# A change to a kernel

A Trainium2 kernel in raw Bass. Each change is traced through the code before it is run; then its result is given, and at the end why.

## The inputs

From the reference program:

~~~python
kernel_name = 'mk_conv_preact_d2_conv_nchw64_r2_24f79a'
~~~

The reference program's inputs, by name, type and shape:

~~~text
x: float32 [32, 32, 56, 56]
L0_conv_w: float32 [32, 32, 3, 3]
L0_conv_gamma: float32 [32]
L0_conv_beta: float32 [32]
L0_conv_bn_mean: float32 [32]
L0_conv_bn_var: float32 [32]
L1_conv_wp_a: float32 [18, 32, 3, 3]
L1_conv_bp_a: float32 [18]
L1_conv_wc_a: float32 [32, 32, 3, 3]
L1_conv_w1_a: float32 [32, 32, 1, 1]
L1_conv_b1_a: float32 [32]
L1_conv_wp_p: float32 [18, 32, 3, 3]
L1_conv_bp_p: float32 [18]
L1_conv_wc_p: float32 [32, 32, 3, 3]
L1_conv_w1_p: float32 [32, 32, 1, 1]
L1_conv_b1_p: float32 [32]
L1_conv_w0: float32 [32, 32, 5, 5]
L1_conv_b0: float32 [32]
~~~

## The kernel

This version passes the check below. Parts that the changes do not touch are left out, as marked.

~~~python
import numpy as np
import concourse.bass as bass
from concourse import mybir
from contextlib import ExitStack
F32 = mybir.dt.float32
BF16 = mybir.dt.bfloat16
U32 = mybir.dt.uint32
ALU = mybir.AluOpType
ACT = mybir.ActivationFunctionType
AX = mybir.AxisListType
B, C, H, W = 32, 32, 56, 56
KW = W // 2 + 1
IMG = H * W
TAPS = 9
NB = 2
QB = 4
NQ = B // QB
# ... lines 18 to 24 stand in the diff
NK = NB * T
SLOTS = 6
NU = NK // SLOTS
# ... lines 28 to 33 stand in the diff
CELL = 4 * C
CG = 4
NG = C // CG
# ... lines 37 to 42 stand in the diff
MAGIC = float(2 ** 23)
PI = float(np.pi)
TWO_PI_HI = 6.28125
TWO_PI_LO = float(2 * np.pi - 6.28125)
# ... lines 47 to 60 stand in the diff
    x1_d = nc.dram_tensor("x1_d", (B * C, IMG), F32, kind="Internal").ap()
    xg_d = nc.dram_tensor("xg_d", (B, C, H, W), F32, kind="Internal").ap()
    table_d = nc.dram_tensor("table_d", (2 * NB * QB * CELLS, CELL), F32, kind="Internal").ap()
    off_d = nc.dram_tensor("off_d", (NB, 128 * T, OFF), F32, kind="Internal").ap()
    point_d = nc.dram_tensor("point_d", (NB, B * H, ROW), F32, kind="Internal").ap()
    def_d = nc.dram_tensor("def_d", (NB, 128 * T * C), F32, kind="Internal").ap()
    table_v = table_d.rearrange("(s x y) k -> s x y k", s=2 * NB * QB, x=TX)
    ctx = ExitStack()
    with ctx:
        def sb(name, shape, dt=F32):
            return ctx.enter_context(nc.sbuf_tensor(name, shape, dt))
        def sem(name):
            return ctx.enter_context(nc.semaphore(name))
# ... lines 74 to 77 left out
        ident = sb("ident", [128, 128])
        base = sb("base", [128, T, OFF])
# ... lines 80 to 90 stand in the diff
        bn_bias = sb("bn_bias", [128, 1])
        small = sb("small", [128, 16])
        stats = sb("stats", [128, 7, 6])
        ones = sb("ones", [128, 128])
        gath = sb("gath", [128, SLOTS, TAPS * CELL])
        idx_slot = sb("idx_slot", [128, SLOTS, TAPS], U32)
        idx_all = sb("idx_all", [128, NK, TAPS], U32)
        wgt = sb("wgt", [128, NK, TAPS, 4])
# ... lines 99 to 105 stand in the diff
            def take(parts, n):
                at[0] += n
# ... lines 108 to 114 stand in the diff
        l_q = take(128, (H + 2) * (W + 2) // 2).bitcast(BF16).rearrange("p (h w) -> p h w", h=H + 2)
# ... lines 116 to 138 stand in the diff
        ps_xt = [ctx.enter_context(nc.psum_tensor(f"ps_xt{i}", [128, 512], F32)) for i in range(HALF)]
        ps_def = ctx.enter_context(nc.psum_tensor("ps_def", [128, 512], F32))
        consts_in = sem("consts_in")
        setup_out = sem("setup_out")
        zeros_ready = sem("zeros_ready")
        turn = [sem("pool_turn"), sem("dve_turn")]
        zeroed = sem("zeroed")
        setup_dve = sem("setup_dve")
        setup_act = sem("setup_act")
        setup_sum = sem("setup_sum")
        stage_open = sem("stage_open")
        front_full = [sem(f"front_full{i}") for i in range(2)]
        front_free = [sem(f"front_free{i}") for i in range(2)]
        back_full = [sem(f"back_full{i}") for i in range(2)]
        back_free = [sem(f"back_free{i}") for i in range(2)]
        x_in = sem("x_in")
# ... lines 155 to 161 left out
        xg_in = sem("xg_in")
# ... lines 163 to 165 left out
        root_ready = sem("root_ready")
        ratio_ready = sem("ratio_ready")
# ... lines 168 to 174 stand in the diff
        x1_in = sem("x1_in")
        angle_ready = sem("angle_ready")
        trig_ready = sem("trig_ready")
        mix_ready = sem("mix_ready")
# ... lines 179 to 190 stand in the diff
        weighted = sem("weighted")
        xo_ready = sem("xo_ready")
# ... lines 193 to 196 left out
        def_out = sem("def_out")
        def wait(eng, s, n):
            if not (isinstance(n, int) and n <= 0):
                eng.wait_ge(s, n)
        def chained(eng, s, per, inst):
            n = [0]
            def link(ins=None):
                if ins is None:
                    assert n[0] == per, (s, n[0], per)
                    return
                n[0] += 1
# ... lines 208 to 222 stand in the diff
            return m * (BACK_FILLS // 2)
        def full(eng, ring, base0, n):
            wait(eng, (front_full if ring is front else back_full)[n % 2], base0 + n // 2 + 1)
            return ring[n % 2]
        def free(eng, ring, base0, n):
# ... lines 228 to 250 stand in the diff
                while m not in pieces and m not in (NU // 2 - 1, NU // 2, NU - 2, NU - 1):
                    m += 1
                mid(q, n, m + 1 - n)
                for name, f, step in pieces.get(m, []):
# ... lines 255 to 272 stand in the diff
            pool.wait_ge(zeroed, NB * QB * 16)
            with pool.Fori(0, NQ) as q:
                with pool.Fori(0, NU) as g:
                    for s in range(SLOTS):
                        pool.wait_ge(idx_ready, q * NK + g * SLOTS + s + 1)
                        pool.sem_inc(turn[0], 1)
# ... lines 279 to 283 left out
        def _(sp):
# ... lines 285 to 287 left out
            for tile, name in loads:
                sl = tuple(slice(None) for _ in tile.shape)
                sp.dma_start(tile[sl], a[name]).then_inc(consts_in, 16)
            sp.dma_start(l_x[:, 0:TAPS * 128], a["w_l0"]).then_inc(consts_in, 16)
            sp.wait_ge(zeros_ready, 1)
            half = NB * QB
            z = l_t[0:half, 0:TY * 2 * C].rearrange("p (y k) -> p y k", y=TY)
            sp.dma_start(table_v[0:half, 0, :, 0:2 * C], z).then_inc(setup_out, 16)
            sp.dma_start(table_v[0:half, H, :, 2 * C:4 * C], z).then_inc(setup_out, 16)
            zt = zeros[0:TX, :].rearrange("p (y k) -> p y k", y=TY)
# ... lines 298 to 375 stand in the diff
                             deform[:, br * T:(br + 1) * T, :].rearrange("p t c -> p (t c)")).then_inc(def_out, 16)
            def mid(q, g, n):
                if isinstance(g, int) and g == NU - 1:
# ... lines 379 to 392 stand in the diff
            pe.wait_ge(setup_dve, 1)
            nc.tensor.matmul(ps_def[:, 0:1], ones[:, :], small[:, 0:1], start=True, stop=True)\
                .then_inc(setup_sum, 1)
# ... lines 396 to 423 left out
            def stage(name, f, step, no):
# ... lines 425 to 439 left out
                elif name[:3] == "fft":
# ... lines 441 to 443 left out
                    if step == 0:
# ... lines 445 to 454 left out
                        for i in range(4):
                            bank = free(pe, front, b0, FK + i)
                            for j in range(4):
                                for r in range(2):
                                    ins = nc.tensor.matmul(
                                        bank[0:PH, j * 4 * KW:(j + 1) * 4 * KW],
# ... lines 461 to 468 stand in the diff
                            for j in range(min(4, KW - 4 * i)):
                                w0 = 4 * i + j
                                ins = nc.tensor.transpose(bank[:, j * PH:(j + 1) * PH],
                                                          s_map[br][:, w0 * C:(w0 + 4) * C], ident[0:PH, 0:PH])
                            ins.then_inc(front_full[(FZ[br] + i) % 2], 1)
# ... lines 474 to 486 stand in the diff
                    b0 = back_base(m)
                    if step == 1:
                        pe.wait_ge(mix_ready, m + 1)
                        for i in range(NG // 2):
                            bank = free(pe, back, b0, BY + i)
# ... lines 492 to 509 left out
                        for i in range(16):
                            bank = free(pe, back, b0, BZ + i)
                            for w0 in range(W_CUTS[i], W_CUTS[i + 1]):
                                j = w0 - W_CUTS[i]
                                ins = nc.tensor.transpose(bank[:, j * PH:(j + 1) * PH],
                                                          k_a[:, w0:w0 + 4, :].rearrange("p w c -> p (w c)"),
                                                          ident[0:PH, 0:PH])
# ... lines 517 to 531 stand in the diff
        def _(act):
            cp = lambda out, in_: nc.scalar.activation(out, in_, ACT.Copy)
            act.wait_ge(consts_in, 16 * 16)
            nc.scalar.activation(sign_w[:, :, :].rearrange("p t o -> p (t o)"), l_x[:, 0:TAPS * 128], ACT.Sign)
            nc.scalar.activation(l_t[:, 1920:1920 + TAPS * 128], l_x[:, 0:TAPS * 128], ACT.Abs).then_inc(setup_act, 1)
# ... lines 537 to 561 left out
            def stage(name, f, step, no):
                if step == 0 and name[:5] != "index":
                    wait(act, stage_open, no)
                if name == "l0":
                    if step == 0:
# ... lines 567 to 569 left out
                        for r in range(RFILLS):
# ... lines 571 to 574 left out
                            act.wait_ge(bn_ready, f * RFILLS + r + 1)
                            act.sem_inc(front_free[r % 2], 1)
# ... lines 577 to 579 left out
                elif name[:3] == "fft":
                    pr = int(name[3])
# ... lines 582 to 588 stand in the diff
                               bank[0:2 * W, 0:8 * H].rearrange("p (m r k) -> p m r k", m=4, r=2))\
                                .then_inc(g_ready, 1)
                            act.wait_ge(g_ready, m * 8 + i + 1)
                            act.sem_inc(front_free[(FX + i) % 2], 1)
                        for i in range(4):
                            bank = full(act, front, b0, FK + i)
                            v = bank[0:PH, 0:16 * KW].rearrange("p (m r k c) -> p r m k c", m=4, r=2, k=KW)
                            for r, dst in ((0, s_re), (1, s_im)):
                                ins = cp(dst.rearrange("p (k c) -> p k c", k=KW)[:, :, i * 8:(i + 1) * 8]
                                         .rearrange("p k (m c) -> p m k c", m=4), v[:, r])
                            ins.then_inc(front_free[(FK + i) % 2], 1)
                        act.wait_ge(front_free[(FK + 3) % 2], b0 + (FK + 3) // 2 + 1)
                        nc.scalar.activation(s_ax, s_re, ACT.Abs)
# ... lines 602 to 617 stand in the diff
                            cp(s_z[:, 4 * i:4 * i + n, :, 2:2 + H],
# ... lines 619 to 624 stand in the diff
                    b0 = back_base(m)
                    if step == 0:
# ... lines 627 to 633 left out
                    if step == 1:
# ... lines 635 to 640 left out
                        for i in range(NG // 2):
# ... lines 642 to 646 left out
                            act.wait_ge(a5_ready, m * (NG // 2) + i + 1)
                            act.sem_inc(back_free[(BA + i) % 2], 1)
                        for i in range(16):
                            bank = full(act, back, b0, BZ + i)
                            w0, w1 = W_CUTS[i], W_CUTS[i + 1]
                            cp(k_z[:, :, 2:2 + H, w0:w1].rearrange("p b h w -> p w b h"),
                               bank[:, 0:(w1 - w0) * PH].rearrange("p (w b h) -> p w b h", w=w1 - w0, b=PB))\
# ... lines 654 to 659 stand in the diff
            v = nc.vector
            dve.wait_ge(setup_act, 1)
            v.memset(zeros, 0.0)
            v.memset(l_t[:, 0:1500 + 420], 0.0).then_inc(zeros_ready, 1)
            v.memset(ones[:, :], 1.0)
            v.tensor_reduce(small[:, 0:1], l_t[:, 1920:1920 + TAPS * 128], AX.X, ALU.add)
            v.tensor_scalar(small[:, 2:3], bnp[:, 3:4], 1e-5, None, ALU.add).then_inc(setup_dve, 1)
# ... lines 667 to 712 left out
            def start():
                for s in range(SLOTS):
                    fill_slot(s, s)
            mid.start = start
            def rstd(link, n_th, f):
                dve.sem_inc(turn[1], 1)
                link(v.bn_aggr(small[:, 10:12], stats[:, :, :].rearrange("p a b -> p (a b)")))
                link(v.tensor_scalar(small[:, 5:6], small[:, 11:12], EPS_GN, None, ALU.add))
                dve.sem_inc(var_ready, 1)
                dve.wait_ge(std_ready, f * 2 + n_th + 1)
                link(v.reciprocal(small[:, 8:9], small[:, 6:7]))
                link(v.tensor_scalar(small[:, 7:8], small[:, 8:9], small[:, 8:9], small[:, 5:6], ALU.mult, ALU.mult))
# ... lines 725 to 731 stand in the diff
                        link = stage.link = chained(dve, chain_l0, DVE_L0, f)
                        v.memset(l_q[:, 0:1, :], 0.0)
# ... lines 734 to 736 left out
                        dve.wait_ge(x_in, f * 16 + 16)
# ... lines 738 to 762 left out
                    dve.sem_inc(xg_ready, 1)
                elif name[:3] == "fft":
                    pr = int(name[3])
# ... lines 766 to 777 stand in the diff
                        v.tensor_tensor(s_tm, s_ax, s_ay, ALU.min)
                        link(v.reciprocal(s_mx, s_mx))
                        v.tensor_tensor(s_at, s_tm, s_mx, ALU.mult).then_inc(ratio_ready, 1)
# ... lines 781 to 788 left out
                        dve.wait_ge(atan_ready, m + 1)
# ... lines 790 to 793 left out
                        link(v.tensor_scalar(s_mx, s_im, 0.0, 0.5, ALU.is_ge, ALU.subtract))
                        link(v.tensor_scalar(s_mx, s_mx, 2.0, None, ALU.mult))
# ... lines 796 to 811 stand in the diff
                    link = chained(dve, chain_idx[br], DVE_IDX - br, f)
                    if br == 0:
                        link(v.tensor_tensor(cell0[:, :], cell_sum[:, :], cell0[:, :], ALU.subtract))
                    dve.wait_ge(off_in, i * 16 + 16)
                    X, Y = slice(0, TAPS), slice(TAPS, OFF)
# ... lines 817 to 835 left out
                    dve.sem_inc(index_done, 1)
                else:
                    pr = int(name[4])
                    m = f * 2 + pr
                    b0 = back_base(m)
                    if step == 0:
# ... lines 842 to 849 stand in the diff
                        link(v.scalar_tensor_tensor(k_ph, k_k, -TWO_PI_HI, k_ph, ALU.mult, ALU.add))
                        link(v.scalar_tensor_tensor(k_ph, k_k, -TWO_PI_LO, k_ph, ALU.mult, ALU.add))
                        v.tensor_scalar(k_ph, k_ph, -PI_BELOW, PI_BELOW, ALU.max, ALU.min).then_inc(angle_ready, 1)
# ... lines 853 to 858 left out
                        for r, t in enumerate((k_cs, k_sn)):
                            p0, p1 = (t[:, i * ROW:(i + 1) * ROW].rearrange("p (w g c) -> p w g c", w=KW, g=NG)
# ... lines 861 to 875 stand in the diff
        k = np.outer(np.arange(n), np.arange(m)) % H
# ... lines 877 to 901 left out
    px = np.arange(128 * T)
# ... lines 903 to 915 left out
def layouts(inputs):
# ... lines 917 to 920 left out
    for b in range(QB):
# ... lines 922 to 929 stand in the diff
        for n in range(TAPS):
            a3, b3 = divmod(n, 3)
            for ch in (n, TAPS + n):
                for dh in range(3):
                    for dw in range(3):
# ... lines 935 to 945 stand in the diff
    for g in range(4):
# ... lines 947 to 953 stand in the diff
    from concourse.bass_utils import run_bass_kernel_spmd
# ... lines 955 to 962 left out
~~~

## The check

Each version is built for the chip and then run in the instruction-level simulator with its race detector on. The run must end, and the outputs must be finite and agree with the reference within bounds. A version can fail by a data race, a semaphore race, a deadlock, NaN or inf, wrong values, a read of memory that it has not written, or a refusal by the build. The simulator fills memory that was never written with NaN and refuses most reads of bytes that still belong to an earlier tile. The race detector takes semaphore waits and drains, with what follows from them, as order. Queue order serves between TensorE's matmuls and transposes, except in the row-tile case below; on another engine it does not order a compute instruction's write after an earlier compute instruction's read, whatever the distance. It also counts as data races, when nothing orders them, two engines on one PSUM bank and 32-partition quadrant, reads included; two matmuls from different row tiles of one tiling mode into one bank and quadrant; and two Pool instructions in which different Q7 cores both read or both write the same 16 partitions, the cores being counted from each operand's start partition. A wait on an engine's compute instruction covers its earlier compute instructions. Most reads of SBUF or PSUM bytes last written under another tensor's name are refused, padding included.

## Change 1, to the kernel above

~~~diff
--- before.py
+++ after.py
@@ -18,7 +18,6 @@
 PB = 2
 PH = PB * H
 ZP = 60
-PO = ZP + H
 SPX = H * KW
 QPX = QB * SPX
 T = -(-QPX // 128)
@@ -28,6 +27,7 @@
 HALF = SLOTS // 2
 OFF = 2 * TAPS
 PT = OFF + C
+PTP = 64
 ROW = KW * C
 TX, TY = H + 1, KW + 1
 CELLS = TX * TY
@@ -37,6 +37,7 @@
 RB = 7
 RFILLS = H // RB
 RPX = RB * W
+CFILLS = RFILLS // 2
 EPS_GN = 1e-5
 EPS_SPEC = 1e-8
 LEVELS = 15.0
@@ -47,14 +48,17 @@
 PI_BELOW = 3.1415925
 L0_FILLS = RFILLS
 KWG = -(-KW // 4)
-OFILLS = 3
-FFT_FILLS = 8 + 4 + NB * (KWG + OFILLS)
+O_COLS = [0, 8, 16, 24, KW]
+OFILLS = len(O_COLS) - 1
+T_COLS = [0, 10, 20, KW]
+TFILLS = len(T_COLS) - 1
+FFT_FILLS = 8 + 4 + NB * (KWG + OFILLS + TFILLS)
 FRONT_FILLS = L0_FILLS + 2 * FFT_FILLS
 WCOLS = W + 1
 W_CUTS = [round(i * WCOLS / 16) for i in range(17)]
-BACK_FILLS = NG // 2 + NG // 2 + 16 + RFILLS
-DVE_L0, DVE_FFT, DVE_IDX, DVE_BACK = 21, 13, 13, 9
-ACT_FFT, ACT_BACK = 1, 2
+BACK_FILLS = NG // 2 + NG // 2 + 16 + CFILLS
+DVE_L0, DVE_FFT, DVE_IDX, DVE_BACK = 21, 13, 13, 10
+ACT_BACK = 2
 def build(nc, a):
     x_rows = a["x"].rearrange("b c h w -> (b c) (h w)")
     out_rows = a["out"].rearrange("b c h w -> (b c) (h w)")
@@ -80,11 +84,11 @@
         mask = sb("mask", [128, T, TAPS])
         cell0 = sb("cell0", [128, T])
         cell_sum = sb("cell_sum", [128, T])
-        w_off = sb("w_off", [128, NB, 4, PT])
-        b_off = sb("b_off", [PO, NB, PT])
+        w_off = sb("w_off", [128, NB, 4, PTP])
+        b_off = sb("b_off", [2 * PTP, NB])
         w_def = sb("w_def", [3 * C, NB, 3, C])
         w5 = sb("w5", [128, 5, 2, C])
-        b5 = sb("b5", [PB * C, 1])
+        b5 = sb("b5", [2 * PB * C, 1])
         bnp = sb("bnp", [128, 4])
         sign_w = sb("sign_w", [128, TAPS, 128], BF16)
         bn_scale = sb("bn_scale", [128, 1])
@@ -99,7 +103,7 @@
         xo = sb("xo", [128, HALF, TAPS * C])
         xo_t = sb("xo_t", [3 * C, HALF, 3 * 128])
         deform = sb("deform", [128, NK, C])
-        US = 27400
+        US = 22100
         u = sb("u", [128, US])
         def areas():
             at = [0]
@@ -108,7 +112,7 @@
                 assert at[0] <= US, at[0]
                 return u[0:parts, at[0] - n:at[0]]
             return take
-        zeros = u[:, US - TY * CELL:US]
+        zeros = gath[:, :, :].rearrange("p s n -> p (s n)")[:, 0:TY * CELL]
         take = areas()
         l_x, l_t, l_s = take(128, IMG), take(128, IMG), take(128, 2 * RPX)
         l_s = l_s.rearrange("p (i n) -> p i n", i=2)
@@ -116,23 +120,27 @@
         take = areas()
         s_x = take(H, PB * C * W).rearrange("p (b n) -> p b n", b=PB)
         s_g = take(2 * W, 16 * 2 * PH).rearrange("p (g r b k) -> p g r b k", g=16, r=2, b=PB)
-        s_re, s_im, s_ax, s_ay, s_ss, s_sq, s_rt, s_tm, s_mx, s_at, s_sw, s_xn = (
-            take(PH, ROW) for _ in range(12))
+        s_re, s_im = take(PH, ROW), take(PH, ROW)
+        s_ax, s_ay, s_ss, s_sq, s_rt, s_tm, s_mx = (u[0:PH, i * ROW:(i + 1) * ROW] for i in range(7))
+        assert 7 * ROW <= PB * C * W + 16 * 2 * PH
+        s_at, s_sw, s_xn = (take(PH, ROW) for _ in range(3))
         s_map = [take(PH, 32 * C) for _ in range(NB)]
         s_z = take(128, KW * PB * ZP).rearrange("p (w b h) -> p w b h", w=KW, b=PB)
-        s_off = [take(PO, KW * OFF).rearrange("p (w o) -> p w o", w=KW) for _ in range(NB)]
-        s_pt = [take(PO, ROW).rearrange("p (w o) -> p w o", w=KW) for _ in range(NB)]
-        take = areas()
-        n_off = take(128, T * OFF).rearrange("p (t o) -> p t o", t=T)
-        n_pos, n_fl, n_gt = (take(128, T * OFF).rearrange("p (t o) -> p t o", t=T) for _ in range(3))
-        n_w1, n_w0 = (take(128, T * OFF).rearrange("p (t o) -> p t o", t=T) for _ in range(2))
-        n_id = take(128, T * TAPS).rearrange("p (t o) -> p t o", t=T)
+        s_zr = s_z.rearrange("p w b h -> p (w b) h")
+        s_t = take(2 * PTP, OFILLS * 4 * PH).rearrange("p (i n) -> p i n", i=OFILLS)
+        s_off = [take(PH, KW * OFF).rearrange("p (w o) -> p w o", w=KW) for _ in range(NB)]
+        s_pt = [take(PH, ROW).rearrange("p (w o) -> p w o", w=KW) for _ in range(NB)]
+        n_area = sb("n_area", [128, 6, T, OFF])
+        n_off, n_pos, n_fl, n_gt, n_w1, n_w0 = (n_area[:, i] for i in range(6))
+        n_id = sb("n_id", [128, T, TAPS])[:, :, :]
         take = areas()
         k_am, k_ph, k_k, k_sn, k_cs = (take(PH, 2 * ROW) for _ in range(5))
+        k_z = u[:, 0:PB * 60 * WCOLS].rearrange("p (b h w) -> p b h w", b=PB, h=60)
+        assert PB * 60 * WCOLS <= 5 * 2 * ROW
+        k_o = u[0:PB * C, 5 * 2 * ROW:5 * 2 * ROW + IMG]
         k_ri = take(PH, 2 * ROW).rearrange("p (r g n) -> p r g n", r=2, g=NG)
         k_y = take(CG * KW, NG * 2 * PH).rearrange("p (g n) -> p g n", g=NG)
         k_a = take(PH, 60 * C).rearrange("p (w c) -> p w c", w=60)
-        k_z = take(128, PB * 60 * WCOLS).rearrange("p (b h w) -> p b h w", b=PB, h=60)
         k_x = take(PB * C, IMG)
         front = [ctx.enter_context(nc.psum_tensor(f"front{i}", [128, 512], F32)) for i in range(2)]
         back = [ctx.enter_context(nc.psum_tensor(f"back{i}", [128, 512], F32)) for i in range(2)]
@@ -168,7 +176,9 @@
         atan_ready = sem("atan_ready")
         map_ready = [sem("amp_ready"), sem("pha_ready")]
         z_ready = sem("z_ready")
-        spec_out = sem("spec_out")
+        t_ready = sem("t_ready")
+        table_out = [sem("table_out0"), sem("table_out1")]
+        off_out = [sem("off_out0"), sem("off_out1")]
         off_in = sem("off_in")
         index_done = sem("index_done")
         parts_in = sem("parts_in")
@@ -179,12 +189,13 @@
         y_ready = sem("y_ready")
         a5_ready = sem("a5_ready")
         z5_ready = sem("z5_ready")
+        conv_ready = sem("conv_ready")
+        sum_ready = sem("sum_ready")
         out_stored = sem("out_stored")
         chain_l0 = sem("chain_l0")
         chain_fft = sem("chain_fft")
         chain_idx = [sem("chain_idx0"), sem("chain_idx1")]
         chain_back = sem("chain_back")
-        achain_fft = sem("achain_fft")
         achain_back = sem("achain_back")
         gathered = [sem(f"gathered{i}") for i in range(SLOTS)]
         idx_ready = sem("idx_ready")
@@ -208,15 +219,16 @@
                 ins.then_inc(s, 1)
                 eng.wait_ge(s, inst * per + n[0])
             return link
-        FIRST_STAGES = 4
         def stage_no(q, name):
-            order = {"index1": 0, "back0": 1, "back1": 2, "l0": 3, "fft0": 4, "fft1": 5, "index0": 6}
-            n = order[name]
-            if isinstance(q, int) and q < 0:
-                return {"l0": 0, "fft0": 1, "fft1": 2, "index0": 3}[name]
-            if isinstance(q, int) and q == 0:
-                return FIRST_STAGES + (0 if name == "index1" else n - 2)
-            return q * 7 + (FIRST_STAGES + 5 - 7) + n
+            order = ("back0", "back1", "l0", "fft0", "fft1")
+            if name not in order:
+                return None
+            n = order.index(name)
+            if isinstance(q, int) and q <= 0:
+                return 3 * (q + 1) + n - 2
+            if isinstance(q, int) and q == NQ:
+                return 5 * NQ - 2 + n
+            return q * 5 + 1 + n
         def fft_base(f, pr):
             return f * (FRONT_FILLS // 2) + L0_FILLS // 2 + pr * (FFT_FILLS // 2)
         def back_base(m):
@@ -228,23 +240,26 @@
             wait(eng, (front_free if ring is front else back_free)[n % 2], base0 + n // 2)
             return ring[n % 2]
         FX, FK = 0, 8
-        FZ = [12, 12 + KWG + OFILLS]
-        FO = [12 + KWG, 12 + 2 * KWG + OFILLS]
+        FZ = [12 + br * (KWG + OFILLS + TFILLS) for br in range(NB)]
+        FO = [n + KWG for n in FZ]
+        FT = [n + OFILLS for n in FO]
         BY, BA, BZ, BO = 0, NG // 2, NG, NG + 16
-        O_CUTS = [0, 10, 20, KW]
         def walk(q, has_back, has_front, mid, stage):
             pieces = {0: [("index1", q, 0)]}
             if has_back:
+                pieces[0] += [("back0", q - 1, 0)]
+                pieces[1] = [("back0", q - 1, 1)]
+                pieces[2] = [("back0", q - 1, 2)]
+                pieces[3] = [("back0", q - 1, 3), ("back1", q - 1, 0)]
+                pieces[4] = [("back1", q - 1, 1)]
+                pieces[5] = [("back1", q - 1, 2)]
+                pieces[6] = [("back1", q - 1, 3)]
+            if has_front:
+                pieces[7] = [("l0", q + 1, 0), ("l0", q + 1, 1)]
                 for pr in range(2):
-                    for s in range(3):
-                        pieces[1 + 3 * pr + s] = [(f"back{pr}", q - 1, s)]
-            if has_front:
-                pieces[7] = [("l0", q + 1, 0)]
-                pieces[8] = [("l0", q + 1, 1)]
-                for pr in range(2):
-                    for s in range(2):
-                        pieces[9 + 2 * pr + s] = [(f"fft{pr}", q + 1, s)]
-                pieces[13] = [("index0", q + 1, 0)]
+                    for s in range(4):
+                        pieces[8 + 4 * pr + s] = [(f"fft{pr}", q + 1, s)]
+                pieces[15] += [("index0", q + 1, 0)]
             n = 0
             while n < NU:
                 m = n
@@ -255,18 +270,18 @@
                     stage(name, f, step, stage_no(q, name))
                 n = m + 1
         def program(eng, mid, stage):
-            for name, steps in (("l0", 2), ("fft0", 2), ("fft1", 2), ("index0", 1)):
+            for name, steps in (("l0", 2), ("fft0", 4), ("fft1", 3), ("index0", 1)):
                 for s in range(steps):
                     stage(name, 0, s, stage_no(-1, name))
-            if eng is not None:
-                mid.start()
+            mid.start()
+            stage("fft1", 0, 3, stage_no(-1, "fft1"))
             walk(0, False, True, mid, stage)
-            with (eng or nc.sync).Fori(1, NQ - 1) as q:
+            with eng.Fori(1, NQ - 1) as q:
                 walk(q, True, True, mid, stage)
             walk(NQ - 1, True, False, mid, stage)
             for pr in range(2):
-                for s in range(3):
-                    stage(f"back{pr}", NQ - 1, s, 7 * (NQ - 1) + 5 + pr)
+                for s in range(4):
+                    stage(f"back{pr}", NQ - 1, s, stage_no(NQ, f"back{pr}"))
         block = ctx.enter_context(nc.Block())
         @block.gpsimd
         def _(pool):
@@ -298,78 +313,86 @@
             for i in range(half):
                 sp.dma_start(table_v[half + i], zt).then_inc(zeroed, 16)
             pad = (128 * T - QPX)
-            sp.dma_start(off_d[:, QPX:, :], l_t[0:NB * pad, 0:OFF].rearrange("p o -> p o")).then_inc(setup_out, 16)
+            sp.dma_start(off_d[:, QPX:, :], l_t[0:NB * pad, 0:OFF]).then_inc(setup_out, 16)
             sp.wait_ge(setup_out, 48)
             def stage(name, f, step, no):
-                if step:
-                    return
                 if name == "l0":
-                    if isinstance(f, int) and f == 0:
-                        sp.wait_ge(setup_sum, 1)
-                    sp.dma_start(l_x, x_rows[bass.ds(f * 128, 128), :]).then_inc(x_in, 16)
+                    if step == 0:
+                        if isinstance(f, int) and f == 0:
+                            sp.wait_ge(setup_sum, 1)
+                        sp.dma_start(l_x, x_rows[bass.ds(f * 128, 128), :]).then_inc(x_in, 16)
+                        return
                     sp.wait_ge(x1_ready, f * RFILLS + RFILLS)
                     sp.dma_start(x1_d[bass.ds(f * 128, 128), :], l_x).then_inc(l0_out, 16)
                     sp.wait_ge(xg_ready, f + 1)
                     sp.dma_start(xg_d[bass.ds(f * QB, QB)].rearrange("b c h w -> (b c) (h w)"), l_t)\
                         .then_inc(l0_out, 16)
                     sp.wait_ge(l0_out, f * 32 + 32)
-                    if isinstance(f, int) and f == 0:
-                        sp.wait_ge(zeroed, NB * QB * 16)
+                    sp.sem_inc(stage_open, 1)
                 elif name[:3] == "fft":
                     pr = int(name[3])
                     m = f * 2 + pr
                     b0 = f * QB + pr * PB
-                    for b in range(PB):
-                        sp.dma_start(s_x[:, b, :].rearrange("p (c w) -> p c w", c=C),
-                                     xg_d[bass.ds(b0 + b, 1)].rearrange("b c h w -> h (b c) w"))\
-                            .then_inc(xg_in, 16)
-                    for br in range(NB):
-                        sp.wait_ge(map_ready[br], m + 1)
+                    if step == 0:
                         for b in range(PB):
-                            for half in range(2):
-                                for par in range(2):
-                                    lo = (par + 1) * C
-                                    src = s_map[br][b * H:(b + 1) * H, lo:lo + (TY // 2) * 2 * C]
-                                    dst = table_v[bass.ds((f % 2) * (NB * QB) + (br * QB + pr * PB + b), 1), 1 - half:1 - half + H, par::2,
-                                                  half * 2 * C:(half + 1) * 2 * C]
-                                    sp.dma_start(dst.rearrange("s x y k -> (s x) y k"),
-                                                 src.rearrange("p (j k) -> p j k", j=TY // 2))\
-                                        .then_inc(spec_out, 16)
-                    for br in range(NB):
-                        last = FO[br] + OFILLS - 1
+                            sp.dma_start(s_x[:, b, :].rearrange("p (c w) -> p c w", c=C),
+                                         xg_d[bass.ds(b0 + b, 1)].rearrange("b c h w -> h (b c) w"))\
+                                .then_inc(xg_in, 16)
+                    elif step == 1:
+                        for br in range(NB):
+                            sp.wait_ge(map_ready[br], m + 1)
+                            for b in range(PB):
+                                table = (f % 2) * (NB * QB) + (br * QB + pr * PB + b)
+                                for half in range(2):
+                                    for par in range(2):
+                                        lo = (par + 1) * C
+                                        src = s_map[br][b * H:(b + 1) * H, lo:lo + (TY // 2) * 2 * C]
+                                        dst = table_v[bass.ds(table, 1), 1 - half:1 - half + H, par::2,
+                                                      half * 2 * C:(half + 1) * 2 * C]
+                                        sp.dma_start(dst.rearrange("s x y k -> (s x) y k"),
+                                                     src.rearrange("p (j k) -> p j k", j=TY // 2))\
+                                            .then_inc(table_out[br], 16)
+                    else:
+                        br = step - 2
+                        last = FT[br] + TFILLS - 1
                         sp.wait_ge(front_free[last % 2], fft_base(f, pr) + last // 2 + 1)
-                        for b in range(PB):
-                            px = (pr * PB + b) * SPX
-                            sp.dma_start(off_d[br, px:px + SPX, :].rearrange("(p w) o -> p w o", w=KW),
-                                         s_off[br][b * ZP:b * ZP + H]).then_inc(spec_out, 16)
-                            sp.dma_start(point_d[br, bass.ds((b0 + b) * H, H), :]
-                                         .rearrange("p (w o) -> p w o", w=KW),
-                                         s_pt[br][b * ZP:b * ZP + H]).then_inc(spec_out, 16)
-                    per = 16 * (NB * 8 + NB * 4)
-                    sp.wait_ge(spec_out, m * per + per)
+                        px = pr * PB * SPX
+                        sp.dma_start(off_d[br, px:px + PB * SPX, :].rearrange("(p w) o -> p w o", w=KW),
+                                     s_off[br]).then_inc(off_out[br], 16)
+                        sp.dma_start(point_d[br, bass.ds(b0 * H, PH), :].rearrange("p (w o) -> p w o", w=KW),
+                                     s_pt[br]).then_inc(off_out[br], 16)
+                        if step == 3:
+                            for i in range(NB):
+                                sp.wait_ge(table_out[i], m * 128 + 128)
+                                sp.wait_ge(off_out[i], m * 32 + 32)
+                            sp.sem_inc(stage_open, 1)
                 elif name[:5] == "index":
                     br = int(name[5])
                     i = f * 2 + br
+                    sp.wait_ge(table_out[br], f * 256 + 256)
+                    sp.wait_ge(off_out[br], f * 64 + 64)
+                    wait(sp, index_done, i)
                     sp.dma_start(n_off, off_d[br].rearrange("(p t) o -> p t o", t=T)).then_inc(off_in, 16)
-                    sp.wait_ge(index_done, i + 1)
+                    sp.wait_ge(off_in, i * 16 + 16)
                 else:
                     pr = int(name[4])
                     m = f * 2 + pr
-                    r0 = f * (QB * H) + pr * PH
-                    wait(sp, def_out, f * 32 + 32)
-                    sp.dma_start(k_am[:, 0:ROW], point_d[0, bass.ds(r0, PH), :]).then_inc(parts_in, 16)
-                    sp.dma_start(k_ph[:, ROW:], point_d[1, bass.ds(r0, PH), :]).then_inc(parts_in, 16)
-                    lo = pr * PB * SPX * C
-                    for br, dst in ((0, k_am[:, ROW:]), (1, k_ph[:, 0:ROW])):
-                        sp.dma_start(dst, def_d[br, lo:lo + PH * ROW].rearrange("(p n) -> p n", p=PH))\
-                            .then_inc(parts_in, 16)
                     rows = f * 128 + pr * PB * C
-                    sp.dma_start(k_x, x1_d[bass.ds(rows, PB * C), :]).then_inc(x1_in, 16)
-                    last = BO + RFILLS - 1
-                    sp.wait_ge(back_free[last % 2], back_base(m) + last // 2 + 1)
-                    sp.dma_start(out_rows[bass.ds(rows, PB * C), :], k_x).then_inc(out_stored, 16)
-                    sp.wait_ge(out_stored, m * 16 + 16)
-                sp.sem_inc(stage_open, 1)
+                    if step == 0:
+                        r0 = f * (QB * H) + pr * PH
+                        sp.wait_ge(def_out, f * 32 + 32)
+                        sp.dma_start(k_am[:, 0:ROW], point_d[0, bass.ds(r0, PH), :]).then_inc(parts_in, 16)
+                        sp.dma_start(k_ph[:, ROW:], point_d[1, bass.ds(r0, PH), :]).then_inc(parts_in, 16)
+                        lo = pr * PB * SPX * C
+                        for br, dst in ((0, k_am[:, ROW:]), (1, k_ph[:, 0:ROW])):
+                            sp.dma_start(dst, def_d[br, lo:lo + PH * ROW].rearrange("(p n) -> p n", p=PH))\
+                                .then_inc(parts_in, 16)
+                        sp.dma_start(k_x, x1_d[bass.ds(rows, PB * C), :]).then_inc(x1_in, 16)
+                    elif step == 3:
+                        sp.wait_ge(sum_ready, m + 1)
+                        sp.dma_start(out_rows[bass.ds(rows, PB * C), :], k_x).then_inc(out_stored, 16)
+                        sp.wait_ge(out_stored, m * 16 + 16)
+                        sp.sem_inc(stage_open, 1)
             def store_deform(q, br):
                 sp.wait_ge(def_ready, q * (2 * NU) + (br + 1) * (NU))
                 sp.dma_start(def_d[br].rearrange("(p n) -> p n", p=128),
@@ -379,14 +402,7 @@
                     store_deform(q, 0)
                     store_deform(q, 1)
             mid.start = lambda: None
-            for name in ("l0", "fft0", "fft1", "index0"):
-                stage(name, 0, 0, 0)
-            walk(0, False, True, mid, stage)
-            with sp.Fori(1, NQ - 1) as q:
-                walk(q, True, True, mid, stage)
-            walk(NQ - 1, True, False, mid, stage)
-            for pr in range(2):
-                stage(f"back{pr}", NQ - 1, 0, 0)
+            program(sp, mid, stage)
         @block.tensor
         def _(pe):
             pe.wait_ge(consts_in, 16 * 16)
@@ -461,8 +477,8 @@
                                         s_g[:, i * 4 + j, r].rearrange("p b k -> p (b k)"), f2[:, r, :],
                                         start=(r == 0), stop=(r == 1))
                             ins.then_inc(front_full[(FK + i) % 2], 1)
-                        return
-                    for br in range(NB):
+                    if step >= 2:
+                        br = step - 2
                         pe.wait_ge(map_ready[br], m + 1)
                         for i in range(KWG):
                             bank = free(pe, front, b0, FZ[br] + i)
@@ -474,13 +490,23 @@
                         pe.wait_ge(z_ready, m * (NB * KWG) + (br + 1) * KWG)
                         for i in range(OFILLS):
                             bank = free(pe, front, b0, FO[br] + i)
-                            for w0 in range(O_CUTS[i], O_CUTS[i + 1]):
-                                j = w0 - O_CUTS[i]
-                                for e in range(4):
-                                    ins = nc.tensor.matmul(bank[0:PO, j * PT:(j + 1) * PT],
-                                                           s_z[:, w0].rearrange("p b h -> p (b h)")[:, e:e + PO], w_off[:, br, e, :],
-                                                           start=(e == 0), stop=(e == 3))
+                            lo, hi = O_COLS[i], O_COLS[i + 1]
+                            groups = ((lo, lo + 4), (lo + 4, hi))
+                            for e in range(4):
+                                for c2, (w0, w1) in enumerate(groups):
+                                    ins = nc.tensor.matmul(
+                                        bank[c2 * PTP:(c2 + 1) * PTP, 0:(w1 - w0) * PH], w_off[:, br, e, :],
+                                        s_zr[:, w0 * PB:w1 * PB, e:e + H], start=(e == 0), stop=(e == 3))
                             ins.then_inc(front_full[(FO[br] + i) % 2], 1)
+                        pe.wait_ge(t_ready, m * (NB * OFILLS) + (br + 1) * OFILLS)
+                        for i in range(TFILLS):
+                            bank = free(pe, front, b0, FT[br] + i)
+                            for w0 in range(T_COLS[i], T_COLS[i + 1]):
+                                c2, j, n = w0 // 4 % 2, w0 - T_COLS[i], w0 % 4
+                                ch = slice(c2 * PTP, c2 * PTP + PT)
+                                ins = nc.tensor.transpose(bank[0:PH, j * PT:(j + 1) * PT],
+                                                          s_t[ch, w0 // 8, n * PH:(n + 1) * PH], ident[ch, ch])
+                            ins.then_inc(front_full[(FT[br] + i) % 2], 1)
                 elif name[:4] == "back":
                     pr = int(name[4])
                     m = f * 2 + pr
@@ -517,15 +543,17 @@
                             ins.then_inc(back_full[(BZ + i) % 2], 1)
                     if step == 2:
                         pe.wait_ge(z5_ready, m * 16 + 16)
-                        for r in range(RFILLS):
+                        for r in range(CFILLS):
                             bank = free(pe, back, b0, BO + r)
-                            for b in range(PB):
-                                for dh in range(5):
-                                    for s in range(2):
-                                        ins = nc.tensor.matmul(
-                                            bank[b * C:(b + 1) * C, 0:RPX], w5[:, dh, s, :],
-                                            k_z[:, b, r * RB + dh:(r + 1) * RB + dh, s:s + W],
-                                            start=(dh == 0 and s == 0), stop=(dh == 4 and s == 1))
+                            for dh in range(5):
+                                for s in range(2):
+                                    for hh in range(2):
+                                        for b in range(PB):
+                                            row = (2 * r + hh) * RB + dh
+                                            ins = nc.tensor.matmul(
+                                                bank[(hh * PB + b) * C:(hh * PB + b + 1) * C, 0:RPX],
+                                                w5[:, dh, s, :], k_z[:, b, row:row + RB, s:s + W],
+                                                start=(dh == 0 and s == 0), stop=(dh == 4 and s == 1))
                             ins.then_inc(back_full[(BO + r) % 2], 1)
             program(pe, mid, stage)
         @block.scalar
@@ -582,7 +610,6 @@
                     m = f * 2 + pr
                     b0 = fft_base(f, pr)
                     if step == 0:
-                        link = chained(act, achain_fft, ACT_FFT, m)
                         for i in range(8):
                             bank = full(act, front, b0, FX + i)
                             cp(s_g[:, (i % 4) * 4:(i % 4) * 4 + 4, :, i // 4, :],
@@ -602,16 +629,13 @@
                         nc.scalar.activation(s_ay, s_im, ACT.Abs)
                         nc.scalar.activation(s_ss, s_re, ACT.Square)
                         nc.scalar.activation(s_sq, s_im, ACT.Square).then_inc(polar_ready, 1)
+                    elif step == 1:
                         act.wait_ge(ss_ready, m + 1)
                         nc.scalar.activation(s_rt, s_ss, ACT.Sqrt).then_inc(root_ready, 1)
                         act.wait_ge(ratio_ready, m + 1)
-                        link(nc.scalar.activation(s_at, s_at, ACT.Arctan))
-                        link()
-                        act.sem_inc(atan_ready, 1)
-                        return
-                    for br in range(NB):
-                        if br == 1:
-                            full(act, front, b0, FO[0] + OFILLS - 1)
+                        nc.scalar.activation(s_at, s_at, ACT.Arctan).then_inc(atan_ready, 1)
+                    else:
+                        br = step - 2
                         for i in range(KWG):
                             bank = full(act, front, b0, FZ[br] + i)
                             n = min(4, KW - 4 * i)
@@ -619,6 +643,26 @@
                                bank[:, 0:n * PH].rearrange("p (m b h) -> p m b h", m=n, b=PB)).then_inc(z_ready, 1)
                             act.wait_ge(z_ready, m * (NB * KWG) + br * KWG + i + 1)
                             act.sem_inc(front_free[(FZ[br] + i) % 2], 1)
+                        for i in range(OFILLS):
+                            bank = full(act, front, b0, FO[br] + i)
+                            last_half = (O_COLS[i + 1] - O_COLS[i] - 4) * PH
+                            if last_half == 4 * PH:
+                                ins = nc.scalar.activation(s_t[:, i, :], bank[:, 0:4 * PH], ACT.Identity,
+                                                           bias=b_off[:, br:br + 1])
+                            else:
+                                nc.scalar.activation(s_t[0:PTP, i, :], bank[0:PTP, 0:4 * PH], ACT.Identity,
+                                                     bias=b_off[0:PTP, br:br + 1])
+                                ins = nc.scalar.activation(s_t[PTP:, i, 0:last_half], bank[PTP:, 0:last_half],
+                                                           ACT.Identity, bias=b_off[PTP:, br:br + 1])
+                            ins.then_inc(t_ready, 1)
+                            act.wait_ge(t_ready, m * (NB * OFILLS) + br * OFILLS + i + 1)
+                            act.sem_inc(front_free[(FO[br] + i) % 2], 1)
+                        for i in range(TFILLS):
+                            bank = full(act, front, b0, FT[br] + i)
+                            lo, hi = T_COLS[i], T_COLS[i + 1]
+                            ps = bank[0:PH, 0:(hi - lo) * PT].rearrange("p (w o) -> p w o", o=PT)
+                            cp(s_off[br][:, lo:hi, :], ps[:, :, 0:OFF])
+                            cp(s_pt[br][:, lo:hi, :], ps[:, :, OFF:PT]).then_inc(front_free[(FT[br] + i) % 2], 1)
                 elif name[:4] == "back":
                     pr = int(name[4])
                     m = f * 2 + pr
@@ -654,6 +698,16 @@
                                 .then_inc(z5_ready, 1)
                             act.wait_ge(z5_ready, m * 16 + i + 1)
                             act.sem_inc(back_free[(BZ + i) % 2], 1)
+                    if step == 2:
+                        for r in range(CFILLS):
+                            bank = full(act, back, b0, BO + r)
+                            for hh in range(2):
+                                part = slice(hh * PB * C, (hh + 1) * PB * C)
+                                ins = nc.scalar.activation(k_o[:, (2 * r + hh) * RPX:(2 * r + hh + 1) * RPX],
+                                                           bank[part, 0:RPX], ACT.Identity, bias=b5[part, :])
+                            ins.then_inc(conv_ready, 1)
+                            act.wait_ge(conv_ready, m * CFILLS + r + 1)
+                            act.sem_inc(back_free[(BO + r) % 2], 1)
             program(act, mid, stage)
         @block.vector
         def _(dve):
@@ -725,7 +779,7 @@
                 link(v.tensor_scalar(small[:, 7:8], small[:, 7:8], -0.5, 1.5, ALU.mult, ALU.add))
                 link(v.tensor_tensor(small[:, 8:9], small[:, 8:9], small[:, 7:8], ALU.mult))
             def stage(name, f, step, no):
-                if step == 0:
+                if step == 0 and name[:5] != "index":
                     wait(dve, stage_open, no)
                 if name == "l0":
                     if step == 0:
@@ -766,12 +820,14 @@
                     m = f * 2 + pr
                     b0 = fft_base(f, pr)
                     if step == 0:
-                        link = chained(dve, chain_fft, DVE_FFT, m)
+                        stage.link = chained(dve, chain_fft, DVE_FFT, m)
                         for br in range(NB):
                             v.memset(s_map[br][:, 0:2 * C], 0.0)
                             v.memset(s_map[br][:, 31 * C:], 0.0)
                         v.memset(s_z[:, :, :, 0:2], 0.0)
                         v.memset(s_z[:, :, :, 58:60], 0.0)
+                    elif step == 1:
+                        link = stage.link
                         dve.wait_ge(polar_ready, m + 1)
                         v.tensor_tensor(s_ss, s_ss, s_sq, ALU.add).then_inc(ss_ready, 1)
                         link(v.scalar_tensor_tensor(s_mx, s_ax, 1e-30, s_ay, ALU.max, ALU.max))
@@ -796,16 +852,6 @@
                         link(v.tensor_tensor(s_map[1][:, 2 * C:(2 + KW) * C], s_at, s_mx, ALU.mult))
                         link()
                         dve.sem_inc(map_ready[1], 1)
-                        return
-                    for br in range(NB):
-                        for i in range(OFILLS):
-                            bank = full(dve, front, b0, FO[br] + i)
-                            lo, hi = O_CUTS[i], O_CUTS[i + 1]
-                            ps = bank[0:PO, 0:(hi - lo) * PT].rearrange("p (w o) -> p w o", o=PT)
-                            bias = b_off[:, br, :].unsqueeze(1).broadcast_to([PO, hi - lo, PT])
-                            v.tensor_tensor(s_off[br][:, lo:hi, :], ps[:, :, 0:OFF], bias[:, :, 0:OFF], ALU.add)
-                            v.tensor_tensor(s_pt[br][:, lo:hi, :], ps[:, :, OFF:PT], bias[:, :, OFF:PT], ALU.add)\
-                                .then_inc(front_free[(FO[br] + i) % 2], 1)
                 elif name[:5] == "index":
                     br = int(name[5])
                     i = f * 2 + br
@@ -842,8 +888,6 @@
                         link = chained(dve, chain_back, DVE_BACK, m)
                         v.memset(k_a[:, 0:2, :], 0.0)
                         v.memset(k_a[:, 2 + W:, :], 0.0)
-                        v.memset(k_z[:, :, 0:2, :], 0.0)
-                        v.memset(k_z[:, :, 2 + H:, :], 0.0)
                         dve.wait_ge(parts_in, m * 64 + 64)
                         link(v.tensor_scalar(k_k, k_ph, 1 / (2 * PI), 1.5 * MAGIC, ALU.mult, ALU.add))
                         link(v.tensor_scalar(k_k, k_k, 1.5 * MAGIC, None, ALU.subtract))
@@ -861,15 +905,14 @@
                                       for i in range(2))
                             ins = v.tensor_tensor(k_ri[:, r].rearrange("p g (w c) -> p w g c", w=KW), p0, p1, ALU.add)
                         link(ins)
+                        v.memset(k_z[:, :, 0:2, :], 0.0)
+                        link(v.memset(k_z[:, :, 2 + H:, :], 0.0))
+                        link()
                         dve.sem_inc(mix_ready, 1)
-                        link()
-                    if step == 2:
+                    if step == 3:
                         dve.wait_ge(x1_in, m * 16 + 16)
-                        for r in range(RFILLS):
-                            bank = full(dve, back, b0, BO + r)
-                            part = k_x[:, r * RPX:(r + 1) * RPX]
-                            v.scalar_tensor_tensor(part, bank[0:PB * C, 0:RPX], b5[:, 0:1], part, ALU.add, ALU.add)\
-                                .then_inc(back_free[(BO + r) % 2], 1)
+                        dve.wait_ge(conv_ready, m * CFILLS + CFILLS)
+                        v.tensor_tensor(k_x, k_x, k_o, ALU.add).then_inc(sum_ready, 1)
             program(dve, mid, stage)
 def constants():
     def trig(n, m):
@@ -922,8 +965,8 @@
         w_l0[b, :, :, :, b, :] = w.transpose(1, 2, 3, 0)
     out["w_l0"] = w_l0.reshape(128, TAPS * 128)
     out["bnp"] = np.stack([np.tile(f["L0_conv_" + n], QB) for n in ("gamma", "beta", "bn_mean", "bn_var")], 1)
-    w_off = np.zeros((4, C, NB, 4, PT), np.float32)
-    b_off = np.zeros((PO, NB, PT), np.float32)
+    w_off = np.zeros((4, C, NB, 4, PTP), np.float32)
+    b_off = np.zeros((2, PTP, NB), np.float32)
     w_def = np.zeros((3, C, NB, 3, C), np.float32)
     for br, s in enumerate("ap"):
         wp, w1, wc = f["L1_conv_wp_" + s], f["L1_conv_w1_" + s], f["L1_conv_wc_" + s]
@@ -935,11 +978,11 @@
                         e, g = dh - 1 - (a3 == 2) + 2, dw - 1 - (b3 == 2) + 2
                         w_off[g, :, br, e, ch] = wp[ch, :, dh, dw]
             w_def[b3, :, br, a3, :] = wc[:, :, (a3 + 1) % 3, (b3 + 1) % 3].T
-        w_off[2, :, br, 2, OFF:] = w1[:, :, 0, 0].T
-        b_off[:, br, 0:OFF] = f["L1_conv_bp_" + s]
-        b_off[:, br, OFF:] = f["L1_conv_b1_" + s]
-    out["w_off"] = w_off.reshape(128, NB, 4, PT)
-    out["b_off"] = b_off
+        w_off[2, :, br, 2, OFF:PT] = w1[:, :, 0, 0].T
+        b_off[:, 0:OFF, br] = f["L1_conv_bp_" + s]
+        b_off[:, OFF:PT, br] = f["L1_conv_b1_" + s]
+    out["w_off"] = w_off.reshape(128, NB, 4, PTP)
+    out["b_off"] = b_off.reshape(2 * PTP, NB)
     out["w_def"] = w_def.reshape(3 * C, NB, 3, C)
     w5 = np.zeros((4, C, 5, 2, C), np.float32)
     w0 = f["L1_conv_w0"]
@@ -947,7 +990,7 @@
         w5[g, :, :, 0, :] = w0[:, :, :, g].transpose(1, 2, 0)
     w5[3, :, :, 1, :] = w0[:, :, :, 4].transpose(1, 2, 0)
     out["w5"] = w5.reshape(128, 5, 2, C)
-    out["b5"] = np.tile(f["L1_conv_b0"], PB).reshape(PB * C, 1)
+    out["b5"] = np.tile(f["L1_conv_b0"], 2 * PB).reshape(2 * PB * C, 1)
     return {k: np.ascontiguousarray(v) for k, v in out.items()}
 def kernel(**inputs):
     import concourse.bacc as bacc
~~~

### Trace

1. The diff, in order.
- Constants: PO goes; PTP = 64, CFILLS = 4, O_COLS, T_COLS and TFILLS = 3 are new; FFT_FILLS, BACK_FILLS and DVE_BACK = 10 change.
- Tiles: w_off widens to 64; b_off and b5 become per-partition columns; u shrinks to 22100; `zeros` moves into gath. s_ax..s_mx move over s_x/s_g, k_z and k_o over dead k areas; s_t is new; n_area and n_id are separate.
- Semaphores: table_out, off_out, t_ready, conv_ready and sum_ready are new; spec_out and achain_fft go.
- stage_no, FT, the walk pieces and the program steps change, and SP now uses program.
- SP stages are stepped; index waits on table_out/off_out.
- PE: O fills are swapped (channels on partitions), T fills are transposes back, conv fills take 4 column groups.
- ACT: polar is split, O and T are evacuated, conv is evacuated to k_o.
- DVE: index guard, split steps, k_z memset moved, one final add.
- Host: w_off, b_off and b5 packing.

2. Space in u. ROW = 928. s_x 3584 + s_g 3584 = 7168; s_re, s_im to 9024; three more to 11808; s_map to 13856; s_z (3480) to 17336; s_t (4*448) to 19128; s_off (2*522) to 20172; s_pt to 22028. This is below 22100. The k areas end at 9280+1856+1792+1920+3136 = 17984. Both fit.

3. Does `zeros` in gath meet a gather? DVE memsets it before `zeros_ready`, SP copies it out, and `pool.wait_ge(zeroed, NB * QB * 16)` = 128 covers all eight DMAs. The removed SP wait on zeroed leaves the f = 1 table write. SP reaches it at piece 9 behind map_ready. DVE has consumed gathers by then, and pool started those after zeroed. Ordered transitively.

4. Stage numbers. First pass: 0, 1, 2. q = 0: 3, 4, 5. q = 1: back0 = 6, fft1 = 10. q = 2: back0 = 11. q = 7: 36, 37. q = NQ = 8: 38, 39. SP increments once per back, l0 and fft stage, in that order within a pass, so each number equals the stages completed. Index gets None; ACT and DVE skip the wait there. PE's opening lines of stage are left out.

5. Could the store of step 3 and the next stage deadlock? Piece 3 holds back0 step 3, then back1 step 0. DVE adds and raises sum_ready, SP stores and raises stage_open, then all enter back1. No cycle. Initial order: fft1 steps 0 to 2, index0, fft1 step 3. index0 needs table_out[0] = 256 (2*8*16) and off_out[0] = 64 (2*2*16). Both pairs are issued by fft1 step 2. It closes.

6. off_d is single-buffered. Its read in index now waits `off_in, i * 16 + 16` on SP, so the next fft's writes follow it. n_off's rewrite follows `index_done, i`. index0 sits at piece 15, before mid 16, where the next q's first fills would need it.

7. Polar aliasing: ACT writes s_ax over s_x after full(FK + 3), whose matmuls come after all reads of s_x and s_g, and after its own g_ready wait. The next s_x load follows map_ready[1], which SP waited for in step 1. Closed.

8. Back aliasing: k_z (6840 columns) covers k_am, k_ph, k_k and part of k_sn. `link(ins)` waits for the mix before the memsets, and the extra link makes ten. PE sees the zeros through mix_ready. k_o at 9280..12416 covers k_ri and k_y, which PE finished before any conv fill; ACT writes after back_full. DVE reads k_o after conv_ready m*4+4. Conv rows reach 7*7+4+7 = 60, the height of k_z.

9. Conv accumulation: four outputs at partitions 0, 32, 64, 96, K = 128, interleaved, each with its own start. The Trainium skill's PSUM page states that first_mm clears the bank times the quadrants written; the four are in different quadrants, so no group loses its bits. BACK_FILLS = 4+4+16+4 = 28 is even.

10. O fills: columns 0, 8, 16, 24, 29. The groups write bank[0:64] and bank[64:128], at most 4*112 = 448 columns. Both take K = 128, so one row tile and two column tiles; disjoint quadrants again. The last group is (28, 29), 112 columns, and ACT reads just those in the lower half. Bias b_off is [128, NB], one column per branch, with the same halves. Weights 50..63 are zero. t_ready reaches 4 per branch and PE waits (br+1)*4. Good.

11. Fill counts: FZ = 12, 27; FO = 20, 35; FT = 24, 39; the last is 41 of 42. Parities run on, and SP waits front_free[0] ≥ base+14 for branch 0 and front_free[1] ≥ base+21 for branch 1. Consistent.

12. T fills, i = 0, w0 = 0..9, all into one `bank`. w0 = 0..3: `c2 = w0 // 4 % 2` = 0, ch = 0:50. w0 = 4..7: c2 = 1, ch = 64:114. w0 = 8, 9: c2 = 0 again. The call is `nc.tensor.transpose(bank[0:PH, j * PT:(j + 1) * PT], s_t[ch, ...], ident[ch, ch])`. Operands contract over 50 partitions starting at 0 or at 64. Is that one row tile? The Trainium skill's TensorE page derives the row position from where the operands start in SBUF: 0 and 64, each 50 rows, so 64-row tiles at positions 0 and 64. Output is 112 columns in both, starting at partition 0: the same tiling mode.

13. Does anything order them? Between w0 = 3 and w0 = 4 there is no wait; the sole wait in the fill is free() before it, and the sole increment follows the last transpose. Both write quadrants 0..3 of the same front bank, at columns 150..199 and 200..249. Disjoint columns do not help: the PSUM page says different row tiles may not access one bank at the same time, that software must synchronise them, and that it measured PSUM_COLLISION or wrong sums there. The check names this pair as a race and denies queue order across row tiles.

14. Middle fill i = 1: w0 = 10, 11 at c2 = 0, 12..15 at c2 = 1, 16..19 at c2 = 0. Last fill: 20..23 at c2 = 1, 24..27 at c2 = 0, 28 at c2 = 1. Every T fill mixes the two tiles, first in fft0 step 2 at f = 0, before any output exists.

15. Remaining: s_off and s_pt are written from bank[0:112] with 10*50 = 500 columns, inside one bank; the merged stores have 112 rows both sides. Host layouts match: b_off (2, 64, NB) flattens to c2*64 + channel, and b5 is tiled four times. Values look right if the transposes land.

16. Weighing: barriers, aliases and counts close. The transposes from row tiles 0 and 64 into one bank and quadrant have no order on any schedule, and they are reached in the first fft stage. The forecast is a data race reported on front0.

Verdict before the run: it fails with a data race (chance of passing: 7 in 100).

### Result

The version failed with a data race.

~~~text
PsumBankConflict: PSUM bank conflict (core 0): PE WRITE(front0) and the earlier PE WRITE(front0) both use PSUM bank 0, partitions 0-31, and nothing orders them: the earlier instruction is PE instruction #202 and engine PE is only synchronized with PE instructions through #198. PSUM collision: two Tensor Engine matmuls from different row tiles (stationary operands at SBUF partitions 0 and 64, tiling mode 64x128) write the same PSUM bank quadrant (partitions 0-111 and 0-111) without ordering. The PE array runs different row tiles of one tiling mode concurrently; on trn2 this is NRT error 1004 (PSUM_COLLISION) at 4 or more fp32 columns per matmul and silently wrong sums at 1-2 columns.
Prior Instruction I-1191 :  PE Matmult out=[dt.float32@front0_set+150:[[512, 112], [1, 50]]] in=[dt.float32@ident_set:[[128, 50], [1, 50]], dt.float32@u_set+17672:[[22100, 50], [1, 112]]] start_tensor_calc=True stop_tensor_calc=True is_transpose=True tile_size=(64, 128) tile_position=(0, 0) 
Current Instruction I-1192 :  PE Matmult out=[dt.float32@front0_set+200:[[512, 112], [1, 50]]] in=[dt.float32@ident_set+8256:[[128, 50], [1, 50]], dt.float32@u_set+1431736:[[22100, 50], [1, 112]]] start_tensor_calc=True stop_tensor_calc=True is_transpose=True tile_size=(64, 128) tile_position=(64, 0) 
~~~

## Trying a fix

Steps 12 to 14 found this fault: PE #202 (I-1191, `front0` column 150, tile_position (0, 0)) and I-1192 (column 200, tile_position (64, 0)) are w0 = 3 and 4. A repair must give each T fill a single row tile, so that `free` orders the two.

~~~diff
--- before.py
+++ after.py
@@ -51,6 +51,6 @@
 O_COLS = [0, 8, 16, 24, KW]
 OFILLS = len(O_COLS) - 1
-T_COLS = [0, 10, 20, KW]
-TFILLS = len(T_COLS) - 1
+T_RUNS = [[(w, min(w + 4, KW)) for w in (lo, lo + 8)] for lo in (0, 16, 4, 20)]
+TFILLS = len(T_RUNS)
 FFT_FILLS = 8 + 4 + NB * (KWG + OFILLS + TFILLS)
 FRONT_FILLS = L0_FILLS + 2 * FFT_FILLS
@@ -502,6 +502,6 @@
                         for i in range(TFILLS):
                             bank = free(pe, front, b0, FT[br] + i)
-                            for w0 in range(T_COLS[i], T_COLS[i + 1]):
-                                c2, j, n = w0 // 4 % 2, w0 - T_COLS[i], w0 % 4
+                            for j, w0 in enumerate(w for run in T_RUNS[i] for w in range(*run)):
+                                c2, n = w0 // 4 % 2, w0 % 4
                                 ch = slice(c2 * PTP, c2 * PTP + PT)
                                 ins = nc.tensor.transpose(bank[0:PH, j * PT:(j + 1) * PT],
@@ -660,8 +660,11 @@
                         for i in range(TFILLS):
                             bank = full(act, front, b0, FT[br] + i)
-                            lo, hi = T_COLS[i], T_COLS[i + 1]
-                            ps = bank[0:PH, 0:(hi - lo) * PT].rearrange("p (w o) -> p w o", o=PT)
-                            cp(s_off[br][:, lo:hi, :], ps[:, :, 0:OFF])
-                            cp(s_pt[br][:, lo:hi, :], ps[:, :, OFF:PT]).then_inc(front_free[(FT[br] + i) % 2], 1)
+                            j = 0
+                            for lo, hi in T_RUNS[i]:
+                                ps = bank[0:PH, j * PT:(j + hi - lo) * PT].rearrange("p (w o) -> p w o", o=PT)
+                                cp(s_off[br][:, lo:hi, :], ps[:, :, 0:OFF])
+                                ins = cp(s_pt[br][:, lo:hi, :], ps[:, :, OFF:PT])
+                                j += hi - lo
+                            ins.then_inc(front_free[(FT[br] + i) % 2], 1)
                 elif name[:4] == "back":
                     pr = int(name[4])
~~~

The first two T fills read from partition 0, the last two from 64; `free` stands between fills that share a bank. TFILLS becomes 4, FFT_FILLS 44, still even, and the last fills are 27 and 43, which the SP wait computes itself. Each bank holds at most 400 columns, and the four fills cover all 29 columns once. The remaining risk is a later fault, since the first run stopped in the first fft stage. Chance of passing: 77 in 100.

The patched version passed the check.

The pass confirms that one row tile per T fill removes the conflict and that the 44-fill count holds; the patched version was not run on a chip. The patch cures the fault. It gives up a little of the packing: four T fills per branch instead of three, and sixteen ACT copies per branch instead of six. All hunks were tested together, none alone. One row tile per fill is not the only repair, as the word "must" above has it: a wait between the transposes of the two tiles inside a fill would also order them.

## Why change 1 failed

The deciding rule is in the message and on the Trainium skill's PSUM page: different row tiles may not write one bank and quadrant at the same time, and disjoint columns do not help. Before the change, the offset matmuls read all 128 partitions of `s_z`, so they used one row tile, and no transposes back existed.

The fault is not only one of the check: at 50 columns per transpose the message and the page's measurement point to error 1004. The failing version was not run on a chip.

The trace in hindsight. The forecast was right. Steps 12 and 13 decided it: they name the start partitions, the 50-row operands, the missing wait and the column ranges that the message shows. Step 14's halves for the later fills recount correctly. Step 1 has one slip: `b5` was already a per-partition column of shape `[PB * C, 1]` and is only doubled, while `b_off` does become columns. Step 8 overstates one overlap: `k_o` ends at column 12416, so it reaches only the first 1280 of the 1792 columns of `k_y`; the ordering it asks for is the same. Step 3 (gathers consumed before the table write) and step 8 (PE done with `k_ri` and `k_y` before any conv fill) rest partly on left-out lines. The patched version leaves the aliased areas, the stage numbers, the column-tiled O and conv fills and the `zeros` move as they were, so its pass settles those doubts for the simulator. Step 11's counts fit the failing version but were replaced: branch 1 now starts at fill 28 and the last fill is 43 of 44, so the pass does not test the old ones.

To carry over. When a change packs several transposes or matmuls into one PSUM bank, list the start partition and row count of each source operand: different row tiles of one tiling mode with a shared output quadrant need a wait or an explicit drain that orders them, even at disjoint columns.
